# A change to a kernel

A Trainium2 kernel in raw Bass. Each change is traced through the code before it is run; then its result is given, and at the end why.

## The inputs

From the reference program:

~~~python
kernel_name = 'mk_adaln_d2_jaxref_r8_3db664'
~~~

The reference program's inputs, by name, type and shape:

~~~text
L0_attn_x: float32 [32, 256, 128]
L0_attn_Wq: float32 [128, 128]
L0_attn_Wk: float32 [32, 128]
L0_attn_Wv: float32 [32, 128]
L0_attn_Wo: float32 [128, 128]
L0_attn_E: float32 [255, 8]
L0_ffn_Wg: float32 [16, 128]
L0_ffn_W1: float32 [16, 128, 128]
L0_ffn_b1: float32 [16, 128]
L0_ffn_W2: float32 [16, 128, 128]
L0_ffn_b2: float32 [16, 128]
L0_ffn_W3: float32 [16, 128, 128]
L0_ffn_b3: float32 [16, 128]
L0_c: float32 [32, 128]
L0_wmod: float32 [128, 768]
L1_attn_W_in: float32 [512, 128]
L1_attn_conv_w: float32 [256, 1, 4]
L1_attn_conv_b: float32 [256]
L1_attn_W_x: float32 [40, 256]
L1_attn_W_dt: float32 [256, 8]
L1_attn_b_dt: float32 [256]
L1_attn_A_log: float32 [256, 16]
L1_attn_D_param: float32 [256]
L1_attn_W_out: float32 [128, 256]
L1_ffn_weight: float32 [128, 128]
L1_ffn_aux_weight1: float32 [128, 128]
L1_ffn_aux_weight2: float32 [128, 128]
L1_ffn_bias: float32 [128]
L1_c: float32 [32, 128]
L1_wmod: float32 [128, 768]
~~~

## The kernel

This version passes the check below. Parts that the changes do not touch are left out, as marked.

~~~python
from contextlib import ExitStack
import concourse.bass as bass
from concourse import mybir
F32 = mybir.dt.float32
BF16 = mybir.dt.bfloat16
ALU = mybir.AluOpType
ACT = mybir.ActivationFunctionType
AX_X = mybir.AxisListType.X
P = 128
B, T, D = 32, 256, 128
PAIRS = B // 2
TOK = 2 * T
TILES = TOK // P
EPS = 1e-5
H, G, HD = 16, 4, 8
QB = 8
NB = T // QB
KROWS = G * HD
QROWS = KROWS + QB * HD
MAX_POS = 128
CHUNKS = 2 * NB // 2
GROUPS = 4
CPG = CHUNKS // GROUPS
BPG = 2 * CPG
PIECES = 4
NE, NG, TOPK, TOPG, ROUTE_SCALE = 16, 4, 4, 2, 2.5
DI, NH, NS, DTR, KC = 256, 2, 16, 8, 4
PARTS = 3
SROWS = PARTS * 32
# ... lines 30 to 36 stand in the diff
    ("conv_b", (P, NH)), ("wx_bc", (P, NH * SROWS)), ("wx_dt", (DTR, DI)), ("wdt_t", (DTR, DI)),
    ("b_dt", (P, NH)), ("a_log", (P, NH * NS)), ("d_par", (P, NH)), ("wout_t", (P, NH * D)),
    ("ffn_w_t", (P, D)), ("ffn_a1", (P, D)), ("ffn_a2", (P, D)), ("ffn_b", (P, 1)),
# ... lines 40 to 42 left out
def build(nc, dram, out):
    ctx = ExitStack()
    with ctx:
        sems = []
        def sb(name, shape, dt=F32):
            return ctx.enter_context(nc.sbuf_tensor(name, shape, dt))
        def sem(name):
            s = ctx.enter_context(nc.semaphore(name))
            sems.append(s)
            return s
        bank = [ctx.enter_context(nc.psum_tensor(f"bank{k}", [P, 512], F32)) for k in range(8)]
        wq_rep = sb("wq_rep", [P, H, QROWS])
        wk_t = sb("wk_t", [P, KROWS])
        wv_t = sb("wv_t", [P, P])
        wo_x = sb("wo_x", [P, G, D])
        wg_t = sb("wg_t", [P, P])
        w1_t = sb("w1_t", [P, NE, P])
        w3_t = sb("w3_t", [P, NE, P])
        w2_t = sb("w2_t", [P, NE, P])
        b1_c = sb("b1_c", [P, NE])
        b3_c = sb("b3_c", [P, NE])
# ... lines 64 to 72 left out
        wout_t = sb("wout_t", [P, NH, D])
        ffn_w = sb("ffn_w", [P, D])
        ffn_b = sb("ffn_b", [P, 1])
# ... lines 76 to 84 left out
        x_a = sb("x_a", [P, TILES, D])
        x_res = sb("x_res", [P, TILES, D])
# ... lines 87 to 91 left out
        k_t = sb("k_t", [KROWS, TOK])
# ... lines 93 to 95 left out
        ke = sb("ke", [QROWS, NB, T])
# ... lines 97 to 106 left out
        x1 = sb("x1", [P, TILES, D])
        x_b = sb("x_b", [P, TILES, D])
        st_b = sb("st_b", [P, TILES, 6])
        mv_b = sb("mv_b", [P, TILES, 2])
        sd_b = sb("sd_b", [P, TILES])
        rstd_b = sb("rstd_b", [P, TILES])
# ... lines 113 to 119 stand in the diff
        picked = sb("picked", [P, TILES, NE])
        equal = sb("equal", [P, TILES, NE])
        prefix = sb("prefix", [P, TILES, NE])
# ... lines 123 to 132 left out
        z_gate = sb("z_gate", [P, NH, TOK])
# ... lines 134 to 138 left out
        th = [cut(k * 512, 512) for k in range(2)]
        zh = [cut(1024 + k * 512, 512) for k in range(2)]
# ... lines 141 to 153 left out
        da = [cut(k * 1024, 1024).rearrange("p (h t) -> p h t", h=NH) for k in range(2)]
        ring = [cut(2048 + k * 1024, 1024).rearrange("p (h t) -> p h t", h=NH) for k in range(RING)]
        c_s = [cut(5120 + k * 512, 512) for k in range(2)]
        loaded = sem("loaded")
        cleared = sem("cleared")
        g0 = sem("g0")
        s_silu = sem("s_silu")
        s_mod = sem("s_mod")
        s_modv = sem("s_modv")
        s_nega = sem("s_nega")
        s_dtx = sem("s_dtx")
        s_m1 = sem("s_m1")
# ... lines 166 to 173 stand in the diff
        sgn = y_a[:, 0:B]
        def flat(t):
            n = len(t.shape)
            return t[:, :] if n == 2 else t[:, :, :].rearrange("p a b -> p (a b)")
        loads = [("wq_rep", flat(wq_rep)), ("wk_t", flat(wk_t)), ("wv_t", flat(wv_t)), ("wo_x", flat(wo_x)),
                 ("e_shift", ke[KROWS:QROWS, :, :].rearrange("p a b -> p (a b)")), ("wg_t", flat(wg_t)),
                 ("w1_t", flat(w1_t)), ("w3_t", flat(w3_t)), ("w2_t", flat(w2_t)), ("b1_c", flat(b1_c)),
                 ("b3_c", flat(b3_c)), ("b2_r", flat(b2_r)), ("c_t", c_t), ("wmod", wmod), ("win_t", flat(win_t)),
                 ("conv_w", flat(conv_w)), ("conv_b", flat(conv_b)), ("wx_bc", flat(wx_bc)), ("wx_dt", wx_dt),
                 ("wdt_t", wdt_t), ("b_dt", flat(b_dt)), ("a_log", flat(neg_a)), ("d_par", flat(d_par)),
# ... lines 184 to 190 stand in the diff
            @block.sync
# ... lines 192 to 198 stand in the diff
                nc.gpsimd.memset(eps_c[:, :], EPS)
                nc.gpsimd.memset(zero64[:, :], 0.0)
            @block.tensor
            def _(pe):
                pe.wait_ge(loaded, LOADED)
# ... lines 204 to 211 left out
                nc.tensor.matmul(bank[3][:, 0:D], ffn_a1, ffn_w_t, start=True, stop=True).then_inc(s_m1, 1)
                pe.wait_ge(s_m1c, 1)
                nc.tensor.matmul(bank[4][:, 0:D], ffn_m1, ffn_a2, start=True, stop=True).then_inc(s_wc, 1)
            @block.scalar
            def _(act):
                act.wait_ge(loaded, LOADED)
# ... lines 218 to 227 left out
            def _(dve):
# ... lines 229 to 235 left out
                for m in range(12):
                    src = bank[0][:, m * B:(m + 1) * B]
# ... lines 238 to 241 left out
                    else:
                        nc.vector.tensor_scalar(sgn, src, 0.0, 2.0, ALU.is_ge, ALU.mult).then_inc(s_modv, 1)
                        nc.vector.tensor_scalar(mod[:, m, :], src, -1.0, None, ALU.mult).then_inc(s_modv, 1)
                        dve.wait_ge(s_modv, n + 2)
                        nc.vector.tensor_tensor(mod[:, m, :], mod[:, m, :], src, ALU.max).then_inc(s_modv, 1)
                        dve.wait_ge(s_modv, n + 3)
                        nc.vector.tensor_scalar(mod[:, m, :], mod[:, m, :], 0.25, None, ALU.max).then_inc(s_modv, 1)
                        n += 4
                        dve.wait_ge(s_modv, n)
# ... lines 251 to 257 stand in the diff
        a_k, a_kc, a_v, a_vc, a_q, a_qm = (sem("a_" + n) for n in ("k", "kc", "v", "vc", "q", "qm"))
        a_s, a_max, a_exp, a_t, a_tc, a_pv, a_ao, a_inv, a_dg, a_r, a_on = (
            sem("a_" + n) for n in ("s", "max", "exp", "t", "tc", "pv", "ao", "inv", "dg", "r", "on"))
        a_wo, a_y, a_back, a_res = (sem("a_" + n) for n in ("wo", "y", "back", "res"))
        m_logit, m_exp, m_ch, m_we, m_wt, m_cp, m_rest, m_mid, m_parts = (
            sem("m_" + n) for n in ("logit", "exp", "ch", "we", "wt", "cp", "rest", "mid", "parts"))
        m_h1, m_h3, m_wb, m_tz, m_a, m_b, m_hh, m_w2 = (sem("m_" + n) for n in ("h1", "h3", "wb", "tz", "a", "b", "hh", "w2"))
        b_y, b_back, b_x = sem("b_y"), sem("b_back"), sem("b_x")
# ... lines 266 to 274 stand in the diff
            with nc.Block() as block:
                @block.sync
                def _(sp):
                    sp.sem_clear(range(numbers[0], numbers[-1] + 1))
        clear_semaphores()
        LN_A = dict(st=st_a, mv=mv_a, sd=sd_a, rstd=rstd_a, xn=xn_a, h=h_a, s_st=a_st, s_mv=a_mv, s_sd=a_sd,
# ... lines 281 to 286 stand in the diff
            return ap[:, b * T:(b + 1) * T]
        def tile(ap, t):
            return ap[:, t * P:(t + 1) * P]
        def ln_vector(dve, L, x, n):
            for t in range(TILES):
                last = nc.vector.bn_stats(L["st"][:, t, :], x[:, t, :])
            last.then_inc(L["s_st"], 1)
            dve.wait_ge(L["s_st"], n)
            for t in range(TILES):
                last = nc.vector.bn_aggr(L["mv"][:, t, :], L["st"][:, t, :])
            last.then_inc(L["s_mv"], 1)
            dve.wait_ge(L["s_sd"], n)
            nc.vector.reciprocal(L["rstd"][:, :], L["sd"][:, :]).then_inc(L["s_rstd"], 1)
            dve.wait_ge(L["s_rstd"], n)
            for t in range(TILES):
                last = nc.vector.tensor_scalar(L["xn"][:, t, :], x[:, t, :], L["mv"][:, t, 0:1], L["rstd"][:, t:t + 1],
                                               ALU.subtract, ALU.mult)
            last.then_inc(L["s_xn"], 1)
        def ln_std_scalar(act, L, n):
            act.wait_ge(L["s_mv"], n)
            nc.scalar.activation(L["sd"][:, :], L["mv"][:, :, 1], ACT.Sqrt, bias=eps_c[:, :]).then_inc(L["s_sd"], 1)
        def ln_out_scalar(act, L, p, shift, scale, src, n):
            act.wait_ge(L["s_tr"], n)
            for b in range(2):
                last = nc.scalar.activation(half(L["h"], b), half(src, b), ACT.Identity, bias=scale_of(shift, p, b),
                                            scale=scale_of(scale, p, b))
            last.then_inc(L["s_h"], 1)
        def ln_tensor(pe, L, dst, n):
            pe.wait_ge(L["s_xn"], n)
            for t in range(TILES):
                last = nc.tensor.transpose(tile(dst, t), L["xn"][:, t, :], ident[:, :])
            last.then_inc(L["s_tr"], 1)
        def gate_scalar(src, y, p, m, done):
            for b in range(2):
                last = nc.scalar.activation(half(y, b), half(src, b), ACT.Identity, bias=0.0, scale=scale_of(m, p, b))
            last.then_inc(done, 1)
        def back_tensor(y, dst, done):
            for t in range(TILES):
                last = nc.tensor.transpose(tile(dst, t), tile(y, t), ident[:, :])
            last.then_inc(done, 1)
# ... lines 327 to 359 stand in the diff
            elif h == 1:
                pe.wait_ge(a_kc, 1)
            else:
                pe.wait_ge(a_qm, h - 1)
            nc.tensor.matmul(bank[h % 2][0:QROWS, :], wq_rep[:, h, :], h_a[:, :], start=True, stop=True).then_inc(a_q, 1)
        def a_query_vector(dve, h):
            dve.wait_ge(a_q, h + 1)
            m = mask_q[:, h // (H // G), :].unsqueeze(1).broadcast_to([QROWS, 2 * NB, QB])
            nc.vector.tensor_tensor(q_st[:, :, h, :], bank[h % 2][0:QROWS, :].rearrange("p (i a) -> p i a", a=QB),
# ... lines 369 to 379 stand in the diff
                    last = nc.tensor.matmul(bank[c % 2][:, k * T:(k + 1) * T],
                                            q_st[:, 2 * c + k, :, :].rearrange("p h a -> p (h a)"), ke[:, i0 + k, :],
                                            start=True, stop=True)
                last.then_inc(a_s, 1)
# ... lines 384 to 430 left out
        def a_chunk_scalar(act, c):
            if c < CHUNKS:
# ... lines 433 to 435 left out
                for k in range(2):
                    i = 2 * c + k
                    last = nc.scalar.activation(probs[:, c % 2, k, :], bank[c % 2][:, k * T:(k + 1) * T], ACT.Exp,
                                                bias=nmax[:, i:i + 1], accum_out=rsum[:, i:i + 1])
# ... lines 440 to 447 left out
            if 0 <= c < CHUNKS:
                act.wait_ge(a_t, c + 1)
                i0 = 2 * (c % CPG)
                nc.scalar.activation(probs_t[:, :, i0:i0 + 2, :].rearrange("p k i c -> p k (i c)"),
                                     bank[2][:, :].rearrange("p (k c) -> p k c", k=2), ACT.Copy).then_inc(a_tc, 1)
        def a_end_tensor(pe):
            pe.wait_ge(a_on, GROUPS)
            for g in range(G):
# ... lines 456 to 461 stand in the diff
            act.wait_ge(a_wo, 1)
            gate_scalar(bank[3], y_a, p, GA, a_y)
        def a_end_vector(dve, with_b):
            dve.wait_ge(a_back, 1)
            dve.wait_ge(xr_in, 16)
# ... lines 467 to 489 stand in the diff
            if keep is not None:
                last = nc.scalar.activation(keep[0:SROWS, :], src[0:SROWS, :], ACT.Copy)
# ... lines 492 to 496 left out
        def split_vector(dve, src, parts, rest_ap, s_cp, s_rest, s_mid, s_done):
            dve.wait_ge(s_cp, 1)
            nc.vector.tensor_tensor(rest_ap[0:SROWS, :], src[0:SROWS, :], parts[:, :], ALU.subtract).then_inc(s_rest, 1)
            dve.wait_ge(s_mid, 1)
            nc.vector.tensor_tensor(parts[64:96, :], rest_ap[64:96, :], parts[64:96, :], ALU.subtract).then_inc(s_done, 1)
        def m_route_vector(dve):
# ... lines 503 to 507 left out
            dve.wait_ge(m_exp, 1)
# ... lines 509 to 541 left out
            link(nc.vector.tensor_scalar(few[:, :], few[:, :], ROUTE_SCALE, None, ALU.mult))
            for k in range(PARTS):
# ... lines 544 to 585 stand in the diff
            nc.vector.tensor_tensor(zh[e % 2], zh[e % 2], bank[6][:, :], ALU.mult).then_inc(m_hh, 1)
        def m_end_tensor(pe):
            m_down_tensor(pe, NE - 1)
            pe.wait_ge(b_y, 1)
            back_tensor(y_b, bank[4], b_back)
# ... lines 591 to 598 stand in the diff
        def s_in_tensor(pe):
            pe.wait_ge(b_h, 2)
            for k in range(4):
                nc.tensor.matmul(bank[4 + k][:, :], win_t[:, k * P:(k + 1) * P], h_b[:, :], start=True, stop=True).then_inc(s_xz, 1)
        def s_in_scalar(act):
            act.wait_ge(s_pad, 1)
            for h in range(NH):
                act.wait_ge(s_xz, h + 1)
                nc.scalar.activation(x_pad[:, h, :, KC - 1:], bank[4 + h][:, :].rearrange("p (b t) -> p b t", b=2),
                                     ACT.Copy).then_inc(s_xp, 1)
        def s_z_scalar(act):
            for h in range(NH):
                act.wait_ge(s_xz, NH + h + 1)
                nc.scalar.activation(gz_t[:, h, :], bank[6 + h][:, :], ACT.Tanh, scale=0.5)
                nc.scalar.activation(z_gate[:, h, :], bank[6 + h][:, :], ACT.Copy, scale=0.5).then_inc(s_z, 1)
        def s_pad_vector(dve):
            dve.wait_ge(m_w2, NE)
            nc.vector.memset(x_pad[:, :, :, 0:KC - 1], 0.0).then_inc(s_pad, 1)
        def s_conv_vector(dve, h):
# ... lines 618 to 627 left out
        def s_conv_scalar(act, h):
            act.wait_ge(s_cv, KC * (h + 1))
            nc.scalar.activation(act_t[:, h, :], acc[:, h, :], ACT.Tanh, bias=conv_b[:, h:h + 1], scale=0.5)
            nc.scalar.activation(act_z[:, h, :], acc[:, h, :], ACT.Identity, bias=conv_b[:, h:h + 1], scale=0.5).then_inc(s_ct, 1)
        def s_gate_vector(dve, h):
            dve.wait_ge(s_ct, h + 1)
            nc.vector.scalar_tensor_tensor(x_conv[:, h, :], act_t[:, h, :], 1.0, act_z[:, h, :], ALU.add, ALU.mult).then_inc(s_xc, 1)
        def s_zgate_vector(dve):
            dve.wait_ge(s_z, NH)
            nc.vector.scalar_tensor_tensor(z_gate[:, :, :], gz_t[:, :, :], 1.0, z_gate[:, :, :], ALU.add, ALU.mult).then_inc(s_zg, 1)
# ... lines 638 to 648 left out
        def s_parts_scalar(act):
            split_scalar(act, bank[4], None, bc_parts, bc_rest, s_bc, s_bcc, s_bcr, s_bcm)
        def s_parts_vector(dve):
            split_vector(dve, bank[4], bc_parts, bc_rest, s_bcc, s_bcr, s_bcm, s_bcp)
# ... lines 653 to 674 left out
        def s_rows_tensor(pe, n):
            if n == 0:
                pe.wait_ge(s_bcp, 1)
                pe.wait_ge(s_sp1, NH)
            else:
                pe.wait_ge(s_dbx, n)
                pe.wait_ge(s_cs, n)
            nc.tensor.matmul(bank[4][:, :], sel_n[:, n, :], bc_parts[:, :], start=True, stop=True).then_inc(s_bb, 1)
            nc.tensor.matmul(bank[5][:, :], sel_n[:, NS + n, :], bc_parts[:, :], start=True, stop=True).then_inc(s_cb, 1)
        def s_sum_tensor(pe, n):
            pe.wait_ge(s_hc, n + 1)
            for h in range(NH):
                last = nc.tensor.matmul(bank[6 + h][:, :], ident[:, :], ring[n % RING][:, h, :], start=(n == 0), stop=(n == NS - 1))
            last.then_inc(s_y, 1)
# ... lines 689 to 699 left out
        def s_scan_vector(dve, n):
# ... lines 701 to 707 left out
            dve.wait_ge(s_dbx, n + 1)
            dve.wait_ge(s_da, n + 1)
# ... lines 710 to 713 left out
            last.then_inc(s_h, 1)
        def s_read_gpsimd(pool, n):
            pool.wait_ge(s_h, n + 1)
            pool.wait_ge(s_cs, n + 1)
            r = ring[n % RING]
            nc.gpsimd.tensor_tensor(r, r, c_s[n % 2].unsqueeze(1).broadcast_to([P, NH, TOK]), ALU.mult).then_inc(s_hc, 1)
        def s_end_vector(dve):
            dve.wait_ge(s_y, NS)
            for h in range(NH):
                last = nc.vector.tensor_tensor(z_gate[:, h, :], z_gate[:, h, :], bank[6 + h][:, :], ALU.mult)
            last.then_inc(s_g, 1)
            dve.wait_ge(s_g, 1)
            for h in range(NH):
# ... lines 727 to 928 stand in the diff
    from concourse.bass_utils import run_bass_kernel_spmd as run
    f = {k: np.asarray(v) for k, v in inputs.items()}
    one = np.float32
    def cols(w):
# ... lines 933 to 940 stand in the diff
    for g in range(G):
        wo_x[:, g, :, g, :] = wo[:, g].transpose(1, 2, 0)
    i, a, k = np.arange(NB), np.arange(QB), np.arange(T)
# ... lines 944 to 958 left out
    sel_r = (ha[:, None] // QB % (H // G) == np.arange(P)[None, :] // 32).astype(one)
    j = np.arange(NG)
    tie = np.tile((j[None, :] < j[:, None]).astype(one).reshape(1, -1), (P, 1))
# ... lines 962 to 968 stand in the diff
        "c_t": np.concatenate([f["L0_c"].T, f["L1_c"].T], 1), "wmod": np.concatenate([f["L0_wmod"], f["L1_wmod"]], 1),
        "win_t": f["L1_attn_W_in"].T, "conv_w": halves(f["L1_attn_conv_w"][:, 0, :]), "conv_b": halves(f["L1_attn_conv_b"][:, None]),
        "wx_bc": halves(np.tile(w_x[DTR:].T, (1, PARTS))), "wx_dt": w_x[:DTR], "wdt_t": f["L1_attn_W_dt"].T,
# ... lines 972 to 986 left out
~~~

## The check

Each version is built for the chip and then run in the instruction-level simulator with its race detector on. The run must end, and the outputs must be finite and agree with the reference within bounds. A version can fail by a data race, a semaphore race, a deadlock, NaN or inf, wrong values, a read of memory that it has not written, or a refusal by the build. The simulator fills memory that was never written with NaN and refuses most reads of bytes that still belong to an earlier tile.

## Change 1, to the kernel above

~~~diff
--- before.py
+++ after.py
@@ -30,7 +30,7 @@
 RING = 3
 SA, CA, GA, SB, CB, GB = range(6)
 IN_SHAPES = [
-    ("x", (PAIRS + 1, TOK, D)), ("wq_rep", (P, H * QROWS)), ("wk_t", (P, KROWS)), ("wv_t", (P, P)),
+    ("x", (PAIRS, TOK, D)), ("wq_rep", (P, H * QROWS)), ("wk_t", (P, KROWS)), ("wv_t", (P, P)),
     ("wo_x", (P, G * D)), ("e_shift", (QB * HD, NB * T)), ("wg_t", (P, P)), ("w1_t", (P, NE * P)),
     ("w3_t", (P, NE * P)), ("w2_t", (P, NE * P)), ("b1_c", (P, NE)), ("b3_c", (P, NE)), ("b2_r", (SROWS, D)),
     ("c_t", (P, 2 * B)), ("wmod", (P, 2 * 6 * D)), ("win_t", (P, 2 * DI)), ("conv_w", (P, NH * KC)),
@@ -113,7 +113,13 @@
         h_b = sb("h_b", [P, TOK])
         y_b = sb("y_b", [P, TOK])
         xn_b = y_b[:, :].rearrange("p (t d) -> p t d", t=TILES)
-        x_out = sb("x_out", [P, TILES, D])
+        st_f = sb("st_f", [P, TILES, 6])
+        mv_f = sb("mv_f", [P, TILES, 2])
+        sd_f = sb("sd_f", [P, TILES])
+        rstd_f = sb("rstd_f", [P, TILES])
+        h_f = sb("h_f", [P, TOK])
+        y_f = sb("y_f", [P, TOK])
+        xn_f = y_f[:, :].rearrange("p (t d) -> p t d", t=TILES)
         gate = sb("gate", [P, TILES, NE])
         score = sb("score", [P, TILES, NE])
         masked = sb("masked", [P, TILES, NE])
@@ -166,8 +172,8 @@
         s_m1c = sem("s_m1c")
         s_wc = sem("s_wc")
         wmod = probs_t[:, :, :, :].rearrange("p a b c -> p (a b c)")[:, 0:2 * 6 * D]
-        c_t = x_out[:, 0, 0:2 * B]
-        c_silu = x_out[:, 1, 0:2 * B]
+        c_t = h_f[:, 0:2 * B]
+        c_silu = h_f[:, 2 * B:4 * B]
         ffn_w_t, ffn_a1, ffn_a2, ffn_m1 = (x_b[:, k, :] for k in range(4))
         wx_dt = y_b[0:DTR, 0:DI]
         wdt_t = y_b[0:DTR, DI:2 * DI]
@@ -184,7 +190,7 @@
                  ("wout_t", flat(wout_t)), ("ffn_w_t", ffn_w_t), ("ffn_a1", ffn_a1), ("ffn_a2", ffn_a2),
                  ("ffn_b", flat(ffn_b)), ("ident", flat(ident)), ("mask_q", flat(mask_q)), ("mask_d", flat(mask_d)),
                  ("sel_r", flat(sel_r)), ("tie", flat(tie)), ("sel_n", flat(sel_n))]
-        LOADED = 16 * (len(loads) + 1)
+        LOADED = 16 * len(loads)
         def x_pair(p):
             return dram["x"][p].rearrange("(t q) d -> q t d", q=P)
         with nc.Block() as block:
@@ -192,7 +198,6 @@
             def _(sp):
                 for name, dst in loads:
                     sp.dma_start(dst, dram[name]).then_inc(loaded, 16)
-                sp.dma_start(x_a[:, :, :], x_pair(0)).then_inc(loaded, 16)
             @block.gpsimd
             def _(pool):
                 nc.gpsimd.memset(we96[:, :, :], 0.0)
@@ -251,7 +256,7 @@
                         nc.vector.scalar_tensor_tensor(mod[:, m, :], sgn, -1.0, mod[:, m, :], ALU.add, ALU.mult).then_inc(s_modv, 1)
                         n += 1
                         dve.wait_ge(s_modv, n)
-        xa_next, xr_in = sem("xa_next"), sem("xr_in")
+        xa_in, xr_in = sem("xa_in"), sem("xr_in")
         ke_in = [sem(f"ke_in{q}") for q in range(PIECES)]
         a_st, a_mv, a_sd, a_rstd, a_xn, a_tr, a_h = (sem("a_" + n) for n in ("st", "mv", "sd", "rstd", "xn", "tr", "h"))
         b_st, b_mv, b_sd, b_rstd, b_xn, b_tr, b_h = (sem("b_" + n) for n in ("st", "mv", "sd", "rstd", "xn", "tr", "h"))
@@ -266,9 +271,11 @@
         s_xz, s_xp, s_pad, s_z, s_zg, s_cv, s_ct, s_xc, s_bc, s_bcc, s_bcr, s_bcm, s_bcp = (
             sem("s_" + n) for n in ("xz", "xp", "pad", "z", "zg", "cv", "ct", "xc", "bc", "bcc", "bcr", "bcm", "bcp"))
         s_dtp, s_sp1, s_sp2, s_sp3, s_spv, s_dt = (sem("s_" + n) for n in ("dtp", "sp1", "sp2", "sp3", "spv", "dt"))
-        s_bb, s_cb, s_da, s_cs, s_dbx, s_h, s_hc, s_y, s_g, s_yv, s_o = (
-            sem("s_" + n) for n in ("bb", "cb", "da", "cs", "dbx", "h", "hc", "y", "g", "yv", "o"))
-        f_m, f_t, f_g, f_x, o_out = sem("f_m"), sem("f_t"), sem("f_g"), sem("f_x"), sem("o_out")
+        s_bb, s_cb, s_da, s_cs, s_dbx, s_h, s_hc, s_y, s_g, s_yv = (
+            sem("s_" + n) for n in ("bb", "cb", "da", "cs", "dbx", "h", "hc", "y", "g", "yv"))
+        f_o, f_y, f_back, f_x3, f_m, f_t, f_g, f_x, o_out = (
+            sem(n) for n in ("f_o", "f_y", "f_back", "f_x3", "f_m", "f_t", "f_g", "f_x", "o_out"))
+        f_st, f_mv, f_sd, f_rstd, f_xn, f_tr, f_h = (sem("f_" + n) for n in ("st", "mv", "sd", "rstd", "xn", "tr", "h"))
         numbers = sorted(s.num for s in sems)
         assert numbers == list(range(numbers[0], numbers[0] + len(sems)))
         def clear_semaphores():
@@ -281,6 +288,8 @@
                     s_rstd=a_rstd, s_xn=a_xn, s_tr=a_tr, s_h=a_h)
         LN_B = dict(st=st_b, mv=mv_b, sd=sd_b, rstd=rstd_b, xn=xn_b, h=h_b, s_st=b_st, s_mv=b_mv, s_sd=b_sd,
                     s_rstd=b_rstd, s_xn=b_xn, s_tr=b_tr, s_h=b_h)
+        LN_F = dict(st=st_f, mv=mv_f, sd=sd_f, rstd=rstd_f, xn=xn_f, h=h_f, s_st=f_st, s_mv=f_mv, s_sd=f_sd,
+                    s_rstd=f_rstd, s_xn=f_xn, s_tr=f_tr, s_h=f_h)
         def scale_of(m, p, b):
             return mod[:, m, bass.ds(2 * p + b, 1)]
         def half(ap, b):
@@ -327,33 +336,26 @@
         def tokens(ap):
             return ap.rearrange("p (t d) -> p t d", t=TILES)
         def a_start_vector(dve):
+            dve.wait_ge(xa_in, 16)
             ln_vector(dve, LN_A, x_a, 1)
-        def a_start_tensor(pe):
-            ln_tensor(pe, LN_A, bank[0], 1)
+        def a_keys_tensor(pe):
             pe.wait_ge(a_h, 1)
             nc.tensor.matmul(bank[1][0:KROWS, :], wk_t[:, :], h_a[:, :], start=True, stop=True).then_inc(a_k, 1)
             for t in range(TILES):
                 last = nc.tensor.matmul(tile(bank[0], t), tile(h_a, t), wv_t[:, :], start=True, stop=True)
             last.then_inc(a_v, 1)
-        def a_start_scalar(act, p):
-            ln_std_scalar(act, LN_A, 1)
-            ln_out_scalar(act, LN_A, p, SA, CA, bank[0], 1)
+        def a_keys_scalar(act, after_scores):
             act.wait_ge(a_k, 1)
+            if after_scores:
+                for q in range(PIECES):
+                    act.wait_ge(ke_in[q], 16)
             nc.scalar.activation(k_t[:, :], bank[1][0:KROWS, :], ACT.Copy).then_inc(a_kc, 1)
             act.wait_ge(a_v, 1)
             nc.scalar.activation(v_s[:, :, :], tokens(bank[0])[:, :, 0:KROWS], ACT.Copy).then_inc(a_vc, 1)
-        def a_loads_sync(sp, p):
-            sp.dma_start(x_res[:, :, :], x_pair(p)).then_inc(xr_in, 16)
-            sp.wait_ge(a_xn, 1)
-            sp.dma_start(x_a[:, :, :], x_pair(p + 1)).then_inc(xa_next, 16)
-            sp.wait_ge(a_kc, 1)
-            for b in range(2):
-                for q in range(PIECES):
-                    if b:
-                        sp.wait_ge(a_s, CHUNKS // 2 // PIECES * (q + 1))
-                    n = NB // PIECES
-                    sp.dma_start(ke[0:KROWS, q * n:(q + 1) * n, :],
-                                 half(k_t, b).unsqueeze(1).broadcast_to([KROWS, n, T])).then_inc(ke_in[q], 16)
+        def a_spread_sync(sp, b, q):
+            n = NB // PIECES
+            sp.dma_start(ke[0:KROWS, q * n:(q + 1) * n, :],
+                         half(k_t, b).unsqueeze(1).broadcast_to([KROWS, n, T])).then_inc(ke_in[q], 16)
         def a_query_tensor(pe, h):
             if h == 0:
                 pe.wait_ge(a_vc, 1)
@@ -369,11 +371,9 @@
                                     m, ALU.mult).then_inc(a_qm, 1)
         def a_chunk_tensor(pe, c):
             if c < CHUNKS:
-                if c == 0:
-                    pe.wait_ge(a_qm, H)
                 b, i0 = c // (CHUNKS // 2), 2 * (c % (CHUNKS // 2))
-                q = i0 // (NB // PIECES)
-                pe.wait_ge(ke_in[q], 16 * (b + 1))
+                if b:
+                    pe.wait_ge(ke_in[i0 // (NB // PIECES)], 16)
                 if c >= 2:
                     pe.wait_ge(a_exp, c - 1)
                 for k in range(2):
@@ -456,6 +456,7 @@
                 last = nc.tensor.matmul(bank[3][:, :].rearrange("p (i a) -> p i a", a=QB), wo_x[:, g, :], ao[:, :, g, :],
                                         start=(g == 0), stop=(g == G - 1))
             last.then_inc(a_wo, 1)
+        def a_back_tensor(pe):
             pe.wait_ge(a_y, 1)
             back_tensor(y_a, bank[2], a_back)
         def a_end_scalar(act, p):
@@ -467,23 +468,20 @@
             if with_b:
                 dve.wait_ge(b_x, 1)
             nc.vector.tensor_tensor(x1[:, :, :], x_res[:, :, :], tokens(bank[2]), ALU.add).then_inc(a_res, 1)
-        def m_start_tensor(pe):
-            ln_tensor(pe, LN_B, bank[4], 1)
+        def m_logits_tensor(pe):
             pe.wait_ge(b_h, 1)
             for t in range(TILES):
                 last = nc.tensor.matmul(tile(bank[5], t), tile(h_b, t), wg_t[:, :], start=True, stop=True)
             last.then_inc(m_logit, 1)
+        def m_logits_scalar(act):
+            act.wait_ge(m_logit, 1)
+            nc.scalar.activation(gate[:, :, :], tokens(bank[5])[:, :, 0:NE], ACT.Exp, scale=-1.0).then_inc(m_exp, 1)
         def m_route_tensor(pe):
             pe.wait_ge(m_we, 1)
             for t in range(TILES):
                 last = nc.tensor.transpose(tile(bank[6], t)[0:SROWS, :], we96[:, t, :], ident[:, :])
             last.then_inc(m_wt, 1)
             m_up_tensor(pe, 0)
-        def m_start_scalar(act, p):
-            ln_std_scalar(act, LN_B, 1)
-            ln_out_scalar(act, LN_B, p, SB, CB, bank[4], 1)
-            act.wait_ge(m_logit, 1)
-            nc.scalar.activation(gate[:, :, :], tokens(bank[5])[:, :, 0:NE], ACT.Exp, scale=-1.0).then_inc(m_exp, 1)
         def split_scalar(act, src, keep, parts, rest_ap, ready, s_cp, s_rest, s_mid):
             act.wait_ge(ready, 1)
             last = nc.scalar.activation(parts[:, :], src[0:SROWS, :], ACT.Copy)
@@ -544,42 +542,46 @@
                 last = nc.vector.tensor_tensor(we96[:, :, 32 * k:32 * k + NE], picked[:, :, :],
                                                few[:, :].unsqueeze(2).broadcast_to([P, TILES, NE]), ALU.mult)
             last.then_inc(m_we, 1)
+        def m_split_vector(dve):
             split_vector(dve, bank[6], w_parts, rest, m_cp, m_rest, m_mid, m_parts)
         def m_route_scalar(act):
             split_scalar(act, bank[6], w_rows, w_parts, rest, m_wt, m_cp, m_rest, m_mid)
-        UP1, UP3 = (2, 4), (3, 5)
         def m_up_tensor(pe, e):
-            if e >= 2:
-                pe.wait_ge(m_hh, e - 1)
-            nc.tensor.matmul(bank[UP1[e % 2]][:, :], w1_t[:, e, :], h_b[:, :], start=True, stop=True).then_inc(m_h1, 1)
-            nc.tensor.matmul(bank[UP3[e % 2]][:, :], w3_t[:, e, :], h_b[:, :], start=True, stop=True).then_inc(m_h3, 1)
+            if e:
+                pe.wait_ge(m_tz, e)
+            nc.tensor.matmul(bank[4][:, :], w1_t[:, e, :], h_b[:, :], start=True, stop=True).then_inc(m_h1, 1)
+            if e:
+                pe.wait_ge(m_b, e)
+            nc.tensor.matmul(bank[5][:, :], w3_t[:, e, :], h_b[:, :], start=True, stop=True).then_inc(m_h3, 1)
         def m_down_tensor(pe, e):
             pe.wait_ge(m_hh, e + 1)
             nc.tensor.matmul(bank[7][:, :], w2_t[:, e, :], zh[e % 2], start=False, stop=(e == NE - 1)).then_inc(m_w2, 1)
-        def m_expert_tensor(pe, e):
+        def m_weight_tensor(pe, e, after_f):
             if e == 0:
                 pe.wait_ge(m_parts, 1)
+                if after_f:
+                    pe.wait_ge(f_x, 1)
                 nc.tensor.matmul(bank[7][:, :], b2_r[:, :], w_rows[0:SROWS, :], start=True, stop=False)
             else:
                 pe.wait_ge(m_hh, e)
             nc.tensor.matmul(bank[6][:, :], sel_n[:, e, :], w_parts[:, :], start=True, stop=True).then_inc(m_wb, 1)
+        def m_expert_tensor(pe, e):
+            if e:
+                m_down_tensor(pe, e - 1)
             if e + 1 < NE:
                 m_up_tensor(pe, e + 1)
-            if e:
-                m_down_tensor(pe, e - 1)
         def m_expert_scalar(act, e):
             act.wait_ge(m_h1, e + 1)
             if e >= 2:
                 act.wait_ge(m_w2, e - 1)
-            src = bank[UP1[e % 2]][:, :]
-            nc.scalar.activation(th[e % 2], src, ACT.Tanh, bias=b1_c[:, e:e + 1], scale=0.5)
-            nc.scalar.activation(zh[e % 2], src, ACT.Identity, bias=b1_c[:, e:e + 1], scale=0.5).then_inc(m_tz, 1)
+            nc.scalar.activation(th[e % 2], bank[4][:, :], ACT.Tanh, bias=b1_c[:, e:e + 1], scale=0.5)
+            nc.scalar.activation(zh[e % 2], bank[4][:, :], ACT.Identity, bias=b1_c[:, e:e + 1], scale=0.5).then_inc(m_tz, 1)
         def m_expert_vector(dve, e):
             dve.wait_ge(m_tz, e + 1)
             nc.vector.scalar_tensor_tensor(zh[e % 2], th[e % 2], 1.0, zh[e % 2], ALU.add, ALU.mult).then_inc(m_a, 1)
             dve.wait_ge(m_h3, e + 1)
             dve.wait_ge(m_a, e + 1)
-            nc.vector.scalar_tensor_tensor(zh[e % 2], bank[UP3[e % 2]][:, :], b3_c[:, e:e + 1], zh[e % 2], ALU.add,
+            nc.vector.scalar_tensor_tensor(zh[e % 2], bank[5][:, :], b3_c[:, e:e + 1], zh[e % 2], ALU.add,
                                            ALU.mult).then_inc(m_b, 1)
             dve.wait_ge(m_wb, e + 1)
             dve.wait_ge(m_b, e + 1)
@@ -591,8 +593,10 @@
         def m_end_scalar(act, p):
             act.wait_ge(m_w2, NE)
             gate_scalar(bank[7], y_b, p, GB, b_y)
-        def m_end_vector(dve):
+        def m_end_vector(dve, after_f):
             dve.wait_ge(b_back, 1)
+            if after_f:
+                dve.wait_ge(o_out, 16)
             nc.vector.tensor_tensor(x_b[:, :, :], x1[:, :, :], tokens(bank[4]), ALU.add).then_inc(b_x, 1)
             dve.wait_ge(b_x, 1)
             ln_vector(dve, LN_B, x_b, 2)
@@ -727,202 +731,263 @@
                 last = nc.vector.scalar_tensor_tensor(z_gate[:, h, :], x_conv[:, h, :], d_par[:, h:h + 1], z_gate[:, h, :],
                                                       ALU.mult, ALU.add)
             last.then_inc(s_yv, 1)
-        def s_end_tensor(pe):
-            pe.wait_ge(s_yv, 1)
+        def f_out_tensor(pe):
             for k in range(NH):
-                last = nc.tensor.matmul(bank[4][:, :], wout_t[:, k, :], z_gate[:, k, :], start=(k == 0), stop=(k == NH - 1))
-            last.then_inc(s_o, 1)
-        def s_gate_scalar(act, p):
-            act.wait_ge(s_o, 1)
-            gate_scalar(bank[4], y_b, p, 6 + GA, b_y)
-        def s_back_tensor(pe):
-            pe.wait_ge(b_y, 2)
-            back_tensor(y_b, bank[5], b_back)
-        def s_res_vector(dve):
-            dve.wait_ge(b_back, 2)
-            nc.vector.tensor_tensor(x_b[:, :, :], x_b[:, :, :], tokens(bank[5]), ALU.add).then_inc(b_x, 1)
-            dve.wait_ge(b_x, 2)
-            ln_vector(dve, LN_B, x_b, 3)
-        def f_tensor(pe):
-            pe.wait_ge(b_h, 3)
-            nc.tensor.matmul(bank[5][:, :], ffn_w[:, :], h_b[:, :], start=True, stop=True).then_inc(f_m, 1)
-        def f_scalar(act, p):
+                last = nc.tensor.matmul(bank[7][:, :], wout_t[:, k, :], z_gate[:, k, :], start=(k == 0), stop=(k == NH - 1))
+            last.then_inc(f_o, 1)
+        def f_out_scalar(act, p):
+            act.wait_ge(f_o, 1)
+            gate_scalar(bank[7], y_f, p, 6 + GA, f_y)
+        def f_res_tensor(pe):
+            pe.wait_ge(f_y, 1)
+            back_tensor(y_f, bank[7], f_back)
+        def f_res_vector(dve):
+            dve.wait_ge(f_back, 1)
+            nc.vector.tensor_tensor(x_b[:, :, :], x_b[:, :, :], tokens(bank[7]), ALU.add).then_inc(f_x3, 1)
+            dve.wait_ge(f_x3, 1)
+            ln_vector(dve, LN_F, x_b, 1)
+        def f_mix_tensor(pe):
+            pe.wait_ge(f_h, 1)
+            nc.tensor.matmul(bank[7][:, :], ffn_w[:, :], h_f[:, :], start=True, stop=True).then_inc(f_m, 1)
+        def f_mix_scalar(act):
             act.wait_ge(f_m, 1)
-            nc.scalar.activation(y_b[:, :], bank[5][:, :], ACT.Tanh, bias=ffn_b[:, :]).then_inc(f_t, 1)
+            nc.scalar.activation(y_f[:, :], bank[7][:, :], ACT.Tanh, bias=ffn_b[:, :]).then_inc(f_t, 1)
         def f_gate_vector(dve, p):
             dve.wait_ge(f_t, 1)
             for b in range(2):
-                last = nc.vector.tensor_scalar(half(y_b, b), half(y_b, b), scale_of(6 + GB, p, b), None, ALU.mult)
+                last = nc.vector.tensor_scalar(half(y_f, b), half(y_f, b), scale_of(6 + GB, p, b), None, ALU.mult)
             last.then_inc(f_g, 1)
-        def f_back_tensor(pe):
+        def f_end_tensor(pe):
             pe.wait_ge(f_g, 1)
-            back_tensor(y_b, bank[6], b_back)
-        def f_res_vector(dve):
-            dve.wait_ge(b_back, 3)
-            nc.vector.tensor_tensor(x_out[:, :, :], x_b[:, :, :], tokens(bank[6]), ALU.add).then_inc(f_x, 1)
-        BEFORE, AFTER = 8, 8
-        assert BEFORE + NS + AFTER == CHUNKS
-        SCANNED = BEFORE + NS
-        def beside_tensor(pe, c):
-            if c == 0:
-                m_end_tensor(pe)
-            elif c == 2:
-                ln_tensor(pe, LN_B, bank[4], 2)
-                s_in_tensor(pe)
-            elif c == 6:
-                s_proj_tensor(pe)
-            elif c == BEFORE - 1:
-                s_rows_tensor(pe, 0)
-            elif BEFORE <= c < SCANNED:
-                if c + 1 < SCANNED:
-                    s_rows_tensor(pe, c - BEFORE + 1)
-                if c > BEFORE:
-                    s_sum_tensor(pe, c - BEFORE - 1)
-            elif c == SCANNED:
-                s_sum_tensor(pe, NS - 1)
-            elif c == SCANNED + 1:
-                s_end_tensor(pe)
-            elif c == SCANNED + 2:
-                s_back_tensor(pe)
-            elif c == SCANNED + 4:
-                ln_tensor(pe, LN_B, bank[4], 3)
-            elif c == SCANNED + 5:
-                f_tensor(pe)
-            elif c == SCANNED + 6:
-                f_back_tensor(pe)
-        def beside_scalar(act, c, p):
-            if c == 0:
-                m_end_scalar(act, p)
-            elif c == 1:
-                ln_std_scalar(act, LN_B, 2)
-            elif c == 2:
-                ln_out_scalar(act, LN_B, p, 6 + SA, 6 + CA, bank[4], 2)
-            elif c == 3:
-                s_in_scalar(act)
-            elif c == 4:
-                s_z_scalar(act)
-                s_conv_scalar(act, 0)
-            elif c == 5:
-                s_conv_scalar(act, 1)
-            elif c == 6:
-                s_parts_scalar(act)
-            elif c == BEFORE - 1:
-                s_step_scalar(act)
-            elif BEFORE <= c < SCANNED:
-                if c == BEFORE:
-                    s_decay_scalar(act, 0)
-                if c + 1 < SCANNED:
-                    s_decay_scalar(act, c - BEFORE + 1)
-            elif c == SCANNED + 1:
-                s_gate_scalar(act, p)
-            elif c == SCANNED + 3:
-                ln_std_scalar(act, LN_B, 3)
-            elif c == SCANNED + 4:
-                ln_out_scalar(act, LN_B, p, 6 + SB, 6 + CB, bank[4], 3)
-            elif c == SCANNED + 5:
-                f_scalar(act, p)
-        def beside_vector(dve, c, p):
-            if c == 0:
-                s_pad_vector(dve)
-            elif c == 1:
-                m_end_vector(dve)
-            elif c == 4:
-                s_conv_vector(dve, 0)
-                s_conv_vector(dve, 1)
-            elif c == 5:
-                s_gate_vector(dve, 0)
-                s_gate_vector(dve, 1)
-                s_zgate_vector(dve)
-            elif c == 6:
-                s_parts_vector(dve)
-            elif c == BEFORE - 1:
-                s_step_vector(dve)
-            elif BEFORE <= c < SCANNED:
-                s_scan_vector(dve, c - BEFORE)
-            elif c == SCANNED + 1:
-                s_end_vector(dve)
-            elif c == SCANNED + 3:
-                s_res_vector(dve)
-            elif c == SCANNED + 6:
-                f_gate_vector(dve, p)
-                f_res_vector(dve)
-        def turn(pa, pb):
-            with_a, with_b = pa is not None, pb is not None
-            slots = CHUNKS + 2 if with_a else CHUNKS
+            back_tensor(y_f, bank[7], f_back)
+        def f_end_vector(dve):
+            dve.wait_ge(f_back, 2)
+            nc.vector.tensor_tensor(x_b[:, :, :], x_b[:, :, :], tokens(bank[7]), ALU.add).then_inc(f_x, 1)
+        ROUTE, PREP = 6, 10
+        EXP0, PREP0 = ROUTE, ROUTE + NE
+        SLOTS = CHUNKS + 2
+        assert PREP0 + PREP == CHUNKS
+        def beside_tensor(pe, c, pb, pf):
+            if pf is not None:
+                if c == 0:
+                    f_out_tensor(pe)
+                elif c == 1:
+                    f_res_tensor(pe)
+                elif c == 2:
+                    ln_tensor(pe, LN_F, bank[7], 1)
+                elif c == 3:
+                    f_mix_tensor(pe)
+                elif c == 4:
+                    f_end_tensor(pe)
+            if pb is not None:
+                if c == 1:
+                    ln_tensor(pe, LN_B, bank[4], 1)
+                    m_logits_tensor(pe)
+                elif c == 4:
+                    m_route_tensor(pe)
+                elif EXP0 <= c < PREP0:
+                    m_weight_tensor(pe, c - EXP0, pf is not None)
+                elif c == PREP0:
+                    m_down_tensor(pe, NE - 1)
+                    pe.wait_ge(b_y, 1)
+                    back_tensor(y_b, bank[4], b_back)
+                elif c == PREP0 + 2:
+                    ln_tensor(pe, LN_B, bank[4], 2)
+                    s_in_tensor(pe)
+                elif c == PREP0 + 6:
+                    s_proj_tensor(pe)
+                elif c == PREP0 + 9:
+                    s_rows_tensor(pe, 0)
+        def beside_scalar(act, c, pb, pf):
+            if pf is not None:
+                if c == 0:
+                    f_out_scalar(act, pf)
+                elif c == 1:
+                    ln_std_scalar(act, LN_F, 1)
+                elif c == 2:
+                    ln_out_scalar(act, LN_F, pf, 6 + SB, 6 + CB, bank[7], 1)
+                elif c == 3:
+                    f_mix_scalar(act)
+            if pb is not None:
+                if c == 0:
+                    ln_std_scalar(act, LN_B, 1)
+                elif c == 1:
+                    ln_out_scalar(act, LN_B, pb, SB, CB, bank[4], 1)
+                elif c == 2:
+                    m_logits_scalar(act)
+                elif c == 4:
+                    m_route_scalar(act)
+                elif EXP0 <= c < PREP0:
+                    m_expert_scalar(act, c - EXP0)
+                elif c == PREP0:
+                    act.wait_ge(m_w2, NE)
+                    gate_scalar(bank[7], y_b, pb, GB, b_y)
+                elif c == PREP0 + 1:
+                    ln_std_scalar(act, LN_B, 2)
+                elif c == PREP0 + 2:
+                    ln_out_scalar(act, LN_B, pb, 6 + SA, 6 + CA, bank[4], 2)
+                elif c == PREP0 + 3:
+                    s_in_scalar(act)
+                elif c == PREP0 + 4:
+                    s_z_scalar(act)
+                    s_conv_scalar(act, 0)
+                elif c == PREP0 + 5:
+                    s_conv_scalar(act, 1)
+                elif c == PREP0 + 6:
+                    s_parts_scalar(act)
+                elif c == PREP0 + 8:
+                    s_step_scalar(act)
+        def beside_vector(dve, c, pb, pf):
+            if pb is not None:
+                if c == 0:
+                    ln_vector(dve, LN_B, x1, 1)
+                elif c == 3:
+                    m_route_vector(dve)
+                elif c == 4:
+                    m_split_vector(dve)
+                elif c == PREP0:
+                    s_pad_vector(dve)
+                elif c == PREP0 + 1:
+                    m_end_vector(dve, pf is not None)
+                elif c == PREP0 + 4:
+                    s_conv_vector(dve, 0)
+                    s_conv_vector(dve, 1)
+                elif c == PREP0 + 5:
+                    s_gate_vector(dve, 0)
+                    s_gate_vector(dve, 1)
+                    s_zgate_vector(dve)
+                elif c == PREP0 + 6:
+                    s_parts_vector(dve)
+                elif c == PREP0 + 8:
+                    s_step_vector(dve)
+            if pf is not None:
+                if c == 1:
+                    f_res_vector(dve)
+                elif c == 4:
+                    f_gate_vector(dve, pf)
+                elif c == 5:
+                    f_end_vector(dve)
+        ASK = 4
+        def heads(n):
+            single = 2 * (NS - ASK) - H
+            k = n - ASK
+            if k < 0:
+                return range(0)
+            return range(k, k + 1) if k < single else range(2 * k - single, 2 * k - single + 2)
+        def start_tensor(pe, n, ps, pn):
+            if n == 0 and ps is not None:
+                a_end_tensor(pe)
+            if n == 1 and ps is not None:
+                a_back_tensor(pe)
+            if pn is not None:
+                if n == 2:
+                    ln_tensor(pe, LN_A, bank[0], 1)
+                elif n == 3:
+                    a_keys_tensor(pe)
+                for h in heads(n):
+                    a_query_tensor(pe, h)
+        def start_scalar(act, n, ps, pn):
+            if n == 0 and ps is not None:
+                a_end_scalar(act, ps)
+            if pn is not None:
+                if n == 1:
+                    ln_std_scalar(act, LN_A, 1)
+                elif n == 2:
+                    ln_out_scalar(act, LN_A, pn, SA, CA, bank[0], 1)
+                elif n == 3:
+                    a_keys_scalar(act, ps is not None)
+        def start_vector(dve, n, ps, pb, pn):
+            if n == 1 and ps is not None:
+                a_end_vector(dve, pb is not None)
+            if pn is not None:
+                if n == 1:
+                    a_start_vector(dve)
+                for h in heads(n):
+                    a_query_vector(dve, h)
+        def turn(ps, pn, pb, pf):
+            slots = range(SLOTS if ps is not None or pb is not None else ROUTE if pf is not None else 0)
+            scan = range(NS if ps is not None or pb is not None or pn is not None else 0)
             with nc.Block() as block:
                 @block.sync
                 def _(sp):
-                    if with_a:
-                        a_loads_sync(sp, pa)
-                        sp.wait_ge(xa_next, 16)
-                    if with_b:
-                        sp.wait_ge(f_x, 1)
-                        sp.dma_start(out[pb].rearrange("(t q) d -> q t d", q=P), x_out[:, :, :]).then_inc(o_out, 16)
+                    if pn is not None:
+                        sp.dma_start(x_a[:, :, :], x_pair(pn)).then_inc(xa_in, 16)
+                    if ps is not None:
+                        sp.dma_start(x_res[:, :, :], x_pair(ps)).then_inc(xr_in, 16)
+                    for q in range(PIECES):
+                        if ps is not None:
+                            sp.wait_ge(a_s, CHUNKS // 2 // PIECES * (q + 1))
+                            a_spread_sync(sp, 1, q)
+                        if q == 1 and pf is not None:
+                            sp.wait_ge(f_x, 1)
+                            sp.dma_start(out[pf].rearrange("(t q) d -> q t d", q=P), x_b[:, :, :]).then_inc(o_out, 16)
+                    if pn is not None:
+                        if ps is not None:
+                            sp.wait_ge(a_s, CHUNKS)
+                        sp.wait_ge(a_kc, 1)
+                        for q in range(PIECES):
+                            a_spread_sync(sp, 0, q)
+                        for q in range(PIECES):
+                            sp.wait_ge(ke_in[q], 16 if ps is None else 32)
+                    if pf is not None:
                         sp.wait_ge(o_out, 16)
                 @block.gpsimd
                 def _(pool):
-                    if with_b:
+                    if pb is not None:
                         for n in range(NS):
                             s_read_gpsimd(pool, n)
                 @block.tensor
                 def _(pe):
-                    if with_a:
-                        a_start_tensor(pe)
-                    if with_b:
-                        m_start_tensor(pe)
-                        m_route_tensor(pe)
-                    for e in range(NE):
-                        if with_a:
-                            a_query_tensor(pe, e)
-                        if with_b:
-                            m_expert_tensor(pe, e)
-                    for c in range(slots):
-                        if with_b:
-                            beside_tensor(pe, c)
-                        if with_a:
+                    for c in slots:
+                        beside_tensor(pe, c, pb, pf)
+                        if ps is not None:
                             a_chunk_tensor(pe, c)
-                    if with_a:
-                        a_end_tensor(pe)
+                        if pb is not None and EXP0 <= c < PREP0:
+                            m_expert_tensor(pe, c - EXP0)
+                    for n in scan:
+                        start_tensor(pe, n, ps, pn)
+                        if pb is not None:
+                            if n:
+                                s_sum_tensor(pe, n - 1)
+                            if n + 1 < NS:
+                                s_rows_tensor(pe, n + 1)
+                    if pb is not None:
+                        s_sum_tensor(pe, NS - 1)
                 @block.scalar
                 def _(act):
-                    if with_a:
-                        a_start_scalar(act, pa)
-                    if with_b:
-                        m_start_scalar(act, pb)
-                        m_route_scalar(act)
-                        for e in range(NE):
-                            m_expert_scalar(act, e)
-                    for c in range(slots):
-                        if with_b:
-                            beside_scalar(act, c, pb)
-                        if with_a:
+                    for c in slots:
+                        beside_scalar(act, c, pb, pf)
+                        if ps is not None:
                             a_chunk_scalar(act, c)
-                    if with_a:
-                        a_end_scalar(act, pa)
+                    if pb is not None:
+                        s_decay_scalar(act, 0)
+                    for n in scan:
+                        start_scalar(act, n, ps, pn)
+                        if pb is not None and n + 1 < NS:
+                            s_decay_scalar(act, n + 1)
                 @block.vector
                 def _(dve):
-                    if with_a:
-                        a_start_vector(dve)
-                    if with_b:
-                        ln_vector(dve, LN_B, x1, 1)
-                        m_route_vector(dve)
-                    for e in range(NE):
-                        if with_a:
-                            a_query_vector(dve, e)
-                        if with_b:
-                            m_expert_vector(dve, e)
-                    for c in range(slots):
-                        if with_b:
-                            beside_vector(dve, c, pb)
-                        if with_a:
+                    for c in slots:
+                        beside_vector(dve, c, pb, pf)
+                        if ps is not None:
                             a_chunk_vector(dve, c)
-                    if with_a:
-                        a_end_vector(dve, with_b)
+                        if pb is not None and EXP0 <= c < PREP0:
+                            m_expert_vector(dve, c - EXP0)
+                    for n in scan:
+                        start_vector(dve, n, ps, pb, pn)
+                        if pb is not None:
+                            s_scan_vector(dve, n)
+                    if pb is not None:
+                        s_end_vector(dve)
             clear_semaphores()
-        turn(0, None)
-        with nc.Fori(0, PAIRS - 1) as p:
-            turn(p + 1, p)
-        turn(None, PAIRS - 1)
+        turn(None, 0, None, None)
+        turn(0, 1, None, None)
+        turn(1, 2, 0, None)
+        with nc.Fori(2, PAIRS - 1) as t:
+            turn(t, t + 1, t - 1, t - 2)
+        turn(PAIRS - 1, None, PAIRS - 2, PAIRS - 3)
+        turn(None, None, PAIRS - 1, PAIRS - 2)
+        turn(None, None, None, PAIRS - 1)
 def kernel(**inputs):
     import numpy as np
     import concourse.bacc as bacc
@@ -933,8 +998,6 @@
         return w.transpose(2, 0, 1).reshape(w.shape[2], -1)
     def halves(w):
         return w.reshape(NH, P, -1).transpose(1, 0, 2).reshape(P, -1)
-    x = np.zeros((PAIRS + 1, TOK, D), one)
-    x[:PAIRS] = f["L0_attn_x"].reshape(PAIRS, TOK, D)
     wq = f["L0_attn_Wq"].reshape(H, HD, D)
     wo = f["L0_attn_Wo"].reshape(D, G, H // G, HD)
     wo_x = np.zeros((H // G, G, HD, G, D), one)
@@ -962,7 +1025,7 @@
     bf16 = mybir.dt.np(BF16)
     sel_n = np.repeat((np.arange(SROWS)[:, None] % 32 == np.arange(32)[None, :]), P, axis=1).astype(bf16)
     arrays = {
-        "x": x, "wq_rep": np.tile(wq.transpose(2, 0, 1), (1, 1, QROWS // HD)), "wk_t": f["L0_attn_Wk"].T,
+        "x": f["L0_attn_x"], "wq_rep": np.tile(wq.transpose(2, 0, 1), (1, 1, QROWS // HD)), "wk_t": f["L0_attn_Wk"].T,
         "wv_t": np.tile(f["L0_attn_Wv"].T, (1, P // KROWS)), "wo_x": wo_x, "e_shift": e_shift,
         "wg_t": np.tile(f["L0_ffn_Wg"].T, (1, P // NE)), "w1_t": cols(f["L0_ffn_W1"]), "w3_t": cols(f["L0_ffn_W3"]),
         "w2_t": cols(f["L0_ffn_W2"]), "b1_c": f["L0_ffn_b1"].T, "b3_c": f["L0_ffn_b3"].T, "b2_r": b2,
~~~

### Trace

1. The diff, hunk by hunk.
 - `IN_SHAPES`: x loses its padding pair. `x_out` goes; `st_f, mv_f, sd_f, rstd_f, h_f, y_f, xn_f` come. `c_t`, `c_silu` move into `h_f`.
 - `LOADED` drops one; the preload of `x_a` goes.
 - Semaphores: `xa_in` for `xa_next`; `s_o` out; the `f_*` sets in. `LN_F` is new.
 - The attention start splits; `a_spread_sync` replaces the broadcast loop; the chunk waits change.
 - Experts' up matmuls use banks 4 and 5 only; `m_split_vector` and `m_weight_tensor` split off.
 - The tail `f_*` works in bank 7 and `y_f`, `h_f`, `x_b`, and stores from `x_b`.
 - `turn(ps, pn, pb, pf)` becomes four-stage; the host x is `f["L0_attn_x"]`.

2. Host shape of x. B=32, T=256, D=128, while `IN_SHAPES` wants (16, 512, 128). The element count matches; the code that reshapes arrays is in left-out lines, and other entries such as `f["L1_attn_W_in"].T`, (128, 512), and `conv_w` (P, NH, KC) by `halves` already rely on it or match. `wo_x` is passed with five dims against (P, G*D), so a reshape exists. Closed.

3. Setup aliases. `c_t = h_f[:, 0:64]`, `c_silu = h_f[:, 64:128]`: `h_f` has 512 columns, disjoint. `load` writes `h_f` before the setup's reads; later writers sit in later Blocks. Space: `x_out` 2048 bytes leaves; `h_f` and `y_f` add 4096, small tiles about 150. Growth is about 2.2 KiB; the total cannot be formed.

4. Semaphores: 16 new, `s_o` gone, net 15 or so. Named in the printed lines: a_ 7+6+11+4, b_ 7+3, m_ 9+8, s_ 13+6+10, f_ 9+7, setup 10+3, ke_in 4, two loads, and eliminated ones: about 139, against the 256 on the core, of which some are reserved. Closed.

5. Turn (None,0,None,None). `slots = range(0)`, `scan = range(16)`. sync loads `x_a`, +16. Vector n=1 `a_start_vector` waits `xa_in` 16. Scalar n=1 std, n=2 out; tensor n=2 transposes, n=3 keys. `heads`: single = 2*12-16 = 8; n=4..11 gives k=0..7; n=12: k=8 → range(8,10); n=15: k=11 → range(14,16). All 16 heads. `a_query_tensor` h=0 waits `a_vc`, h=1 `a_kc`, h≥2 `a_qm >= h-1`. With two heads at n=12 no cycle arises. The query bank 0 was read by the `a_v` copy (`a_vc`), bank 1 by `a_kc`. Fine.

6. Sync end of that turn: `a_kc` waited, four spreads, each awaited at 16. The Block ends and the semaphores are cleared; `ke` holds batch 0. In the next turn chunks with b=0 need no wait. Good.

7. Turn with ps. `a_s` counts one per chunk; CHUNKS=32, so pieces wait 4,8,12,16, and NB/PIECES=8 blocks, chunk i0//8: four chunks a piece. Spread b=1 after `a_s` 4(q+1) reads `k_t` of batch 1, still the ps pair until `a_keys_scalar`, which waits `ke_in[q]>=16` when `after_scores`. The `ke_in` values 16 then 32: the second spread follows `a_s>=32` and `a_kc`, which itself followed 16 on all. Ordered. `q_st` is overwritten by `a_query_vector`: it waits `a_q`, issued on the PE after all chunks; the score matmuls complete in order before it. `a_q` increments on a later matmul, so the reads are over.

8. Does the sync engine stall on the store? At q==1 it waits `f_x` before spreads q=2,3. `f_x` comes from vector slot c=5. The PE at chunk c=24 waits `ke_in[2]`; chunk 16 waits `ke_in[0]`, and slot 5 needs only b=0 chunks. No cycle. `x_b` write in `m_end_vector` waits `o_out` 16, at slot 23. PE chunk 24 needs spread q=2, which follows `f_x`, not `o_out`. Fine. Who reads `x_b` in turn pf? `f_res_vector` at slot 1 and `f_end_vector` at slot 5, before slot 23. But the vector's own readings: `x_b` holds pair pf from the previous turn. Good. For pf without pb in the last turn, `slots=range(6)`, f_end at c=5. Good.

9. Carried data across turns. `z_gate` of pair pf is written by `s_end_vector`, read by `f_out_tensor` at slot 0, next turn; it is rewritten by `s_z_scalar` at slot 26, whose `s_xz` wait follows the PE. Good. `y_f`: gate scalar writes, PE transposes (`f_back`), `xn_f` writes by vector after `f_back`; tanh after `f_m`, where the PE's transposes precede. `f_gate_vector` waits `f_t`, then PE `f_g`, `f_back` 2. Bank 7: every step waits on the previous reader: transposes after `f_y`; LN transposes wait `f_xn`, which follows `f_x3`'s read; mix after `f_h`; end after `f_g`, itself after `f_t`. Then experts: the bias matmul waits `f_x`. Good.

10. Does bank 7 clash with the attention? Attention uses banks 0, 1, 2, 3 as printed. The experts' up matmuls formerly used 2 and 3 besides 4 and 5, now 4 and 5. Bank 6 is weights; `m_weight_tensor` e>0 waits `m_hh >= e`, whose read frees bank 6. The order within slot: weight(e), chunk, then expert(e): down(e-1), up(e+1). up(e+1) waits `m_tz >= e+1` and `m_b >= e+1`, using its own argument. `m_up_tensor(pe,e)` with e:=e+1 waits `m_tz, e+1`: expert e's activation, reading bank 4. Vector `m_b` of e needs `m_h3` e+1, already issued. No cycle. `m_expert_vector` runs after the chunk's vector part; scalar `m_expert_scalar` waits `m_h1 e+1` and `m_w2 e-1`, both issued in earlier slots: down(e-2) sits in slot e-1. Good. up(0) comes in slot 4 on bank 4 after the LN transposes were read: `m_we` follows `m_exp`, which follows `b_h`. Bank 5 read by `m_exp`. Good.

11. Slot 22: down(15) waits `m_hh` 16, vector slot 21. `b_y` wait, then bank 4 transposes; bank 4's readers done. `s_pad_vector` waits `m_w2` 16. `m_end_scalar` equivalent prints inline. `y_b` as `xn_b`: previous readers on the PE finished by `m_logit`. Scratch sharing: `th`, `zh` lie in `cut` 0..2047; `da`, `ring`, `c_s` occupy 0..6143. What other cuts share with is left out; `s_step` now stands in slot 30, `s_rows(0)` in slot 31.

12. `s_rows_tensor(pe,0)` at slot 31 writes banks 4, 5 after `s_bcp` and `s_sp1 >= NH`; `s_sp1` comes from scalar slot 30. In the scan, the PE at n issues start, sum(n-1), rows(n+1): rows(n+1) waits `s_dbx >= n+1` from scan(n) and `s_cs >= n+1` from decay(n), which both need rows(n), issued before. sum(n-1) waits `s_hc n`. Good. But vector n=1 runs `a_end_vector`, waiting `a_back`, before scan(1). `a_back` comes from PE n=1 start, waiting `a_y`, scalar n=0, waiting `a_wo`, PE n=0. Scalar decay(1) follows. No cycle.

13. `a_end_vector` writes `x1` while pb is in the same turn. It waits `b_x >= 1`, from `m_end_vector`, the last reader of x1. `b_x` is now incremented once only. Good. Vector n=1 then `a_start_vector` writes `xn_a`; is that an alias in `y_a`? The `y_a` transposes read by the PE signal `a_back`, waited on just before. If `h_a`/`ao` alias, the lines are left out.

14. Bank 0 in the scan: LN transposes at n=2 wait `a_xn`; scalar readers of bank 0 (exp of chunk 30) precede `a_exp`, whose chain reaches `a_t`, `a_on`, `a_wo`, `a_back`. Bank 2 after `a_res`: in the next turn, across the Block. Vector queries at n≥4 versus scan: vector query h waits `a_q`; the PE at n has issued start(n) after rows(n), before sum(n-1) that wants only scan(n-1). PE query at n=12, h=9 waits `a_qm` 8. Good. Scalar `a_keys_scalar` at n=3 precedes decay(4); PE keys at n=3 wait `a_h`. PE rows(3) was issued at n=2, so scan(3) proceeds. Good.

15. Loop arguments: Fori(2, 15) covers t=2..14, t+1 ≤ 15; afterwards turn(15,None,14,13), turn(None,None,15,14), turn(None,None,None,15). Outputs 0..12, 13, 14, 15 covered. In turn(15,None,...) `x_res` loads, spreads q with waits; the b=1 spreads' `ke_in` are awaited by chunks. In turn(None,None,15,14) the store at q==1 still runs. `xa_in` is unwaited by sync, but the vector waits it. `x_res` load against the previous turn: `a_res` finished.

16. In turn(1,2,0,None), `after_f` is False, so no `f_x` wait; bank 7 is unused earlier. `range` objects as `slots` iterate repeatedly. `dram["x"][p]` takes `t+1` and `out[pf]` takes `t-2`: register expressions as `p+1` was; `bass.ds(2 * p + b, 1)` with p = t-1 or t-2 becomes 2*(t-2)+b, an affine form.

17. Weighing: nothing printed fails. The riskiest new access is the rewrite of `k_t` for the next pair while `ke` spreads read it, closed by `act.wait_ge(ke_in[q], 16)`; next is the overwrite of `x_b`, closed by `dve.wait_ge(o_out, 16)`. Left-out aliases of attention buffers and the space total are the residue. The forecast is a pass.

Verdict before the run: it passes the check (chance of passing: 77 in 100).

### Result

The version deadlocked.

~~~text
DeadlockException: Deadlock detected!
simulate(): machine quiescent with 43 timeline(s) still parked — deadlock:
  core 0 I-3016: parked on SemWait { wait: SyncWait { sync_type: semaphore, id: 137, ant_name: Some("a_s"), wait_mode: sem_ge_imm, wait_value: Some(8), wait_reg: None }, receive_overhead_ns: 0 }
  core 0 I-3043: parked on SemWait { wait: SyncWait { sync_type: semaphore, id: 196, ant_name: Some("s_h"), wait_mode: sem_ge_imm, wait_value: Some(1), wait_reg: None }, receive_overhead_ns: 8 }
  core 0 I-3144: parked on SemWait { wait: SyncWait { sync_type: semaphore, id: 207, ant_name: Some("f_g"), wait_mode: sem_ge_imm, wait_value: Some(1), wait_reg: None }, receive_overhead_ns: 29 }
  core 0 I-3901: parked on SemWait { wait: SyncWait { sync_type: semaphore, id: 156, ant_name: Some("m_wt"), wait_mode: sem_ge_imm, wait_value: Some(1), wait_reg: None }, receive_overhead_ns: 8 }
~~~

## Trying a fix

Four of the 43 parked timelines are printed. The tensor queue waits for `f_g` in `f_end_tensor`, slot 4; scalar waits for `m_wt` in `m_route_scalar`, slot 4. In `beside_vector` the `pb` branch comes first, so `m_split_vector` waits for `m_cp` ahead of `f_gate_vector`, which raises `f_g`. `m_cp` comes from scalar after `m_wt`, and `m_wt` from `m_route_tensor`, queued behind `f_end_tensor`. That closes a ring wherever `pb` and `pf` are both set, first in the `Fori` turn. Sync's `a_s` 8 and GPSIMD's `s_h` 1 are downstream. The change's `elif c == 4:` over `f_end_tensor` set it off. A repair must let `m_route_tensor` issue before that wait; slot 5 does so in one line and matches `f_end_vector`. The other printed slots show no such ring.

~~~diff
--- before.py
+++ after.py
@@ -778,5 +778,5 @@
                 elif c == 3:
                     f_mix_tensor(pe)
-                elif c == 4:
+                elif c == 5:
                     f_end_tensor(pe)
             if pb is not None:
~~~

Slot 4 can now finish route, split and gate in turn; slot 5 transposes after `f_g`, and `f_end_vector` there takes `f_back` 2. Slot 5 is inside `range(ROUTE)`, and bank 7 stays free until slot 6, which waits for `f_x`. No count or space changes. What remains is a second fault that the deadlock hid, such as a left-out buffer alias between experts and attention chunks; a pass is likelier. Chance of passing: 80 in 100.

The patched version passed the check.

The pass confirms that the cycle is gone in the simulator; the patched version was not run on a chip. The patch cures the fault; `f_end_tensor` now comes behind chunk 4's matmuls on the tensor queue. The line that raises `m_cp` is left out, and the vector queue's own wait is not among the four printed; that link rests on `split_scalar`, which waits for `m_wt` first and takes `m_cp` as its `s_cp`. "A repair must let `m_route_tensor` issue before that wait" is false: calling `f_gate_vector` before `m_split_vector` in slot 4 would break the ring too.

## Why change 1 failed

The rule that decides is that each engine's stream stops at an unmet wait. The Trainium skill's tensor engine page lets the PE pull only LDWEIGHTS ahead, with matmuls in program order. Before the change, `m_route_tensor` ran ahead of the slots and the tail after the scan, so no tail wait stood in front of routing. The cycle does not depend on timing, so a chip would hang too (not run).

The trace in hindsight. Step 9 left the gap, though the waits that it names are in the code. It followed bank 7 and `y_f`, writing "`f_gate_vector` waits `f_t`, then PE `f_g`", and treated that chain as if no other stage shared the queues. Step 8's "slot 5 needs only b=0 chunks. No cycle." is false: it did not walk slot 4, which comes before slot 5 and holds the ring. No step listed slot 4 on all three engines with both stages live, though the printed bodies show that `beside_tensor` places `pf` before `pb` and `beside_vector` the reverse.

Step 10's placing of up(0) in slot 4 assumed that the PE gets past the `f_g` wait.

Step 4 miscounted. Eleven `f_` semaphores are new (`xa_in` only replaces `xa_next`) and `s_o` goes, a net of 10, not about 15. The semaphores declared in the printed lines come to 117, not 139. Neither figure affects the verdict. Step 2 gives `conv_w` as (P, NH, KC), but `halves` returns (P, NH * KC), which is what `IN_SHAPES` asks for; this does not affect the verdict either. Step 17's "nothing printed fails" is false.

To carry over. When two pipeline stages are interleaved slot by slot on several in-order engines, write each engine's order through all the slots where both stages are live, and follow the waits across the stages and the slots. Check most closely where one engine runs the stages in the opposite order to another.
